# A change to a kernel

A Trainium2 kernel in raw Bass. Each change is traced through the code before it is run; then its result is given, and at the end why.

## The inputs

The reference program's inputs, by name, type and shape:

~~~text
L0_attn_u: float32 [4, 2048, 512]
L0_attn_W_omega: float32 [64, 512]
L0_attn_b_omega: float32 [64]
L0_attn_W_zeta: float32 [64, 512]
L0_attn_b_zeta: float32 [64]
L0_attn_W_B: float32 [128, 512]
L0_attn_b_B: float32 [128]
L0_attn_C: float32 [512, 128]
L0_attn_D_mat: float32 [512, 512]
L0_ffn_W_r: float32 [512, 512]
L0_ffn_W_k: float32 [512, 512]
L0_ffn_W_v: float32 [512, 512]
L0_ffn_mu_r: float32 [512]
L0_ffn_mu_k: float32 [512]
L0_c: float32 [4, 512]
L0_wmod: float32 [512, 3072]
~~~

## The kernel

This version passes the check below. Parts that the changes do not touch are left out, as marked.

~~~python
from contextlib import ExitStack
import numpy as np
import concourse.bass as bass
from concourse import mybir
F32 = mybir.dt.float32
F32R = mybir.dt.float32r
ALU = mybir.AluOpType
ACT = mybir.ActivationFunctionType
B, T, D, M = 4, 2048, 512, 64
P = 128
KC = D // P
CHUNK, UNIT, HALF = 512, 256, 256
CPB = T // CHUNK
UPB = T // UNIT
NCHUNK, NUNIT = B * CPB, B * UPB
TPU, TPC = UNIT // P, CHUNK // P
LEVELS = HALF.bit_length() - 1
DT, OMEGA_MIN, OMEGA_MAX, EPS, GATE_MIN = 0.01, 1e-4, 100.0, 1e-5, 0.25
EXP_CAP = 1e30
A_R, A_K, B_R, B_K, SHIFT, FIRST_R, FIRST_K, NTAB = 0, 4, 8, 12, 16, 20, 24, 28
STEP_NEG_ABS, STEP_COEFFS = 3, 11
STEP_TREE = STEP_COEFFS + 11 + 4 * (LEVELS - 1)
STEP_ROOTS = STEP_TREE + 8
STEPS = STEP_ROOTS + 3 * (LEVELS - 1) + 5
EVEN_SOLO, ODD_SOLO = 20, 8
SPLIT_LEVEL = 3
EDGES = 3 + 5 * (UPB - 1)
def build(nc, d):
    ctx = ExitStack()
    with ctx:
        def sb(name, shape, dt=F32):
            return ctx.enter_context(nc.sbuf_tensor(name, shape, dt))
        def sem(name):
            return ctx.enter_context(nc.semaphore(name))
# ... lines 35 to 61 left out
        h_full = sb("h_full", [P, KC, CHUNK])
# ... lines 63 to 69 left out
        xn2 = sb("xn2", [P, TPU, D])
        last_n = sb("last_n", [P, KC])
# ... lines 72 to 93 left out
        def banks(name):
            return ctx.enter_context(nc.psum_tensor(name, [P, 2, 512], F32))
        ps_kr, ps_tv, ps_pt, ps_cd = banks("ps_kr"), banks("ps_tv"), banks("ps_pt"), banks("ps_cd")
# ... lines 97 to 116 left out
        s_xn1 = sem("s_xn1")
        s_t1 = sem("s_t1")
        s_h = sem("s_h")
        s_h_hi, s_h_lo = sem("s_h_hi"), sem("s_h_lo")
# ... lines 121 to 135 left out
        s_t2 = sem("s_t2")
        s_prev = sem("s_prev")
        s_edge = sem("s_edge")
        s_mix = sem("s_mix")
# ... lines 140 to 153 left out
        def mod_piece(v):
            return d["wmod"][:, v * D:(v + 1) * D].rearrange("(k p) n -> p k n", p=P)
        def weight_piece(name):
            return d[name].rearrange("(k p) n -> p k n", p=P)
        PIECES = {"sa": 0, "ca": 1, "proj": 2, "wc": 3, "wd": 0, "ga": 1, "sb": 2, "gb": 1, "wr": 2, "cb": 0,
                  "wv": 1, "wk": 0}
        MOD_PART = {"sa": 0, "ca": 1, "ga": 2, "sb": 3, "cb": 4, "gb": 5}
        MODS = [p for p in PIECES if p in MOD_PART]
        WEIGHTS = {"proj": proj, "wd": wd, "wc": wc, "wk": wk, "wr": wr, "wv": wv}
        CUTS = [p for p in PIECES if p in WEIGHTS]
# ... lines 164 to 169 left out
        def weight_views(what):
            hi, lo = WEIGHTS[what]
            src = stage[PIECES[what]]
            if what == "wc":
                return hi[:, :], lo[:, :], src[:, 0, :]
            return hi[:, :, :], lo[:, :, :], src[:, :, 0:hi.shape[2]]
        block = ctx.enter_context(nc.Block())
        @block.sync
        def _(sp):
# ... lines 179 to 203 left out
            sp.wait_ge(s_gate, 2)
            sp.dma_start(rows[0], xn2[0:B, 0, :]).then_inc(s_rows, 16)
            sp.dma_start(rows[1], xn2[0:B, 1, :]).then_inc(s_rows, 16)
            sp.wait_ge(s_rows, 32)
            sp.dma_start(gate_a[:, :], rows[0, 0:1, :].partition_broadcast(P)).then_inc(s_gate_a, 16)
# ... lines 209 to 213 left out
            def slots(b, last):
                for s in range(UPB):
                    u = b * UPB + s
                    if s == 6 and not last:
                        sp.wait_ge(s_gated, (b + 1) * (UPB * TPU))
                        sp.dma_start(gate_a[:, :], rows[0, bass.ds(b + 1, 1), :].partition_broadcast(P))\
                          .then_inc(s_gate_a, 16)
                    if not (last and s + 3 >= UPB):
                        sp.wait_ge(s_stored, u * 16 + 16)
                        sp.dma_start(x2[:, (s + 3) % 4], x_units[u + 3]).then_inc(s_x2in[(s + 3) % 4], 16)
                    if s % 2 == 0 and not (last and s // 2 + 3 >= CPB):
                        q = b * CPB + s // 2 + 3
                        sp.wait_ge(s_t1, q * KC)
                        sp.dma_start(x_in[:, :, :], x_rows[q]).then_inc(s_xin, 16)
                    sp.wait_ge(s_out, u * TPU + 2 * TPU)
                    sp.dma_start(out_units[u], x2[:, s % 4]).then_inc(s_stored, 16)
                if not last:
                    sp.dma_start(gate_b[:, :], rows[1, bass.ds(b + 1, 1), :].partition_broadcast(P))\
                      .then_inc(s_gate_b, 16)
# ... lines 233 to 237 left out
        def _(pe):
            def product(out, act, weight, acc0=True, acc1=True):
                n = len(act[0])
                mm = None
                for a, w in ((0, 0), (0, 1), (1, 0)):
                    for k in range(n):
                        mm = pe.matmul(out, act[a][k], weight[w][k],
                                       start=acc0 and a == 0 and w == 0 and k == 0,
                                       stop=acc1 and a == 1 and k == n - 1)
                return mm
            def t1_blocks(q, ks):
                for k in ks:
                    for i in range(TPC):
                        mm = pe.transpose(ps_pt[:, k % 2, i * P:(i + 1) * P],
                                          x_in[:, i, k * P:(k + 1) * P], ident[:, :])
                    mm.then_inc(s_t1, 1)
            def projections(q, par):
                pe.wait_ge(s_h_hi, q * KC + KC)
                pe.wait_ge(s_h_lo, q * KC + KC)
                for m in range(2):
                    product(ps_pt[:, m, :],
                            [[proj[w][:, k, m * P:(m + 1) * P] for k in range(KC)] for w in range(2)],
                            [[h[par][w][:, k, :] for k in range(KC)] for w in range(2)]).then_inc(s_p, 1)
            def h_part(s, banks, tiles=range(TPU)):
                par, at = (s // 2) % 2, (s % 2) * UNIT
                for i in tiles:
                    t = slice(at + i * P, at + (i + 1) * P)
                    product(banks[:, i, :], [[h[par][w][:, k, t] for k in range(KC)] for w in range(2)],
                            [[wd[w][:, k, :] for k in range(KC)] for w in range(2)], acc1=False)
            def states_part(s, banks, tiles=range(TPU)):
                for i in tiles:
                    t = slice((s % 2) * UNIT + i * P, (s % 2) * UNIT + (i + 1) * P)
                    product(banks[:, i, :], [[xss[w][:, t]] for w in range(2)],
                            [[wc[w][:, :]] for w in range(2)], acc0=False).then_inc(s_cd, 1)
            def t2_blocks(u):
                pe.wait_ge(s_xn2, u * TPU + TPU)
                for k in range(KC):
                    for i in range(TPU):
                        at = (k % 2) * UNIT + i * P
                        mm = pe.transpose(ps_tv[:, k // 2, at:at + P], xn2[:, i, k * P:(k + 1) * P],
                                          ident[:, :])
                    mm.then_inc(s_t2, 1)
            def modulation(what):
                n = MODS.index(what)
                pe.wait_ge(s_stage[PIECES[what]], LANDED[what])
                if n >= 2:
                    pe.wait_ge(s_row, n - 1)
                w = stage[PIECES[what]]
                for k in range(KC):
                    mm = pe.matmul(ps_cd[0:B, n % 2, :], silu_c[:, k, :], w[:, k, :],
                                   start=(k == 0), stop=(k == KC - 1))
                mm.then_inc(s_mod, 1)
            def row_to_columns(what, n):
                pe.wait_ge(s_row, MODS.index(what) + 1)
                if n >= 2:
                    pe.wait_ge(s_tab_h, 1)
                for k in range(KC):
                    mm = pe.transpose(ps_tv[:, n % 2, k * B:(k + 1) * B], rt[0:B, n % 2, k * P:(k + 1) * P],
                                      ident[0:B, 0:B])
                mm.then_inc(s_cols, 1)
            def transposed_in(q):
                pe.wait_ge(s_xn1, TPC * (q + 1))
                t1_blocks(q, (0, 1))
                for k in (2, 3):
                    pe.wait_ge(s_h, q * KC + k - 1)
                    t1_blocks(q, (k,))
            pe.wait_ge(s_const, 64)
            pe.wait_ge(s_silu, 2)
            modulation("sa")
            modulation("ca")
            row_to_columns("sa", 0)
            row_to_columns("ca", 1)
            transposed_in(0)
            modulation("ga")
            modulation("sb")
            pe.wait_ge(s_h, KC)
            pe.wait_ge(s_cut, CUTS.index("proj") + 1)
            projections(0, 0)
            modulation("gb")
            pe.wait_ge(s_pev, 1)
            transposed_in(1)
            modulation("cb")
            row_to_columns("sb", 2)
            row_to_columns("cb", 3)
            pe.wait_ge(s_h, 2 * KC)
            projections(1, 1)
            pe.wait_ge(s_cut, CUTS.index("wd") + 1)
            pe.wait_ge(s_row, len(MODS))
            h_part(0, ps_cd)
            h_part(1, ps_kr)
            pe.wait_ge(s_xs_hi, 1)
            pe.wait_ge(s_xs_lo, 1)
            states_part(0, ps_cd)
            states_part(1, ps_kr)
            pe.wait_ge(s_pev, 2)
            transposed_in(2)
            pe.wait_ge(s_tab_m, 1)
            t2_blocks(0)
            def k_product(u):
                pe.wait_ge(s_mix_hi[0], u * 2 + 2)
                pe.wait_ge(s_mix_lo[0], u * 2 + 2)
                pe.wait_ge(s_rt, u * TPU + TPU)
                for m in range(KC):
                    mm = product(ps_kr[:, m // 2, (m % 2) * UNIT:(m % 2 + 1) * UNIT],
                                 [[wk[w][:, k, m * P:(m + 1) * P] for k in range(KC)] for w in range(2)],
                                 [[mixs[0][w][:, k, :] for k in range(KC)] for w in range(2)])
                    if m % 2:
                        mm.then_inc(s_k, 1)
            def r_product(u):
                pe.wait_ge(s_mix_hi[1], u * 2 + 2)
                pe.wait_ge(s_mix_lo[1], u * 2 + 2)
                pe.wait_ge(s_relu, u * 2 + 2)
                for i in range(TPU):
                    product(ps_kr[:, i, :],
                            [[mixs[1][w][:, k, i * P:(i + 1) * P] for k in range(KC)] for w in range(2)],
                            [[wr[w][:, k, :] for k in range(KC)] for w in range(2)]).then_inc(s_r, 1)
            def v_product(u, mixes_before):
                pe.wait_ge(s_kk_hi, u * 2 + 2)
                pe.wait_ge(s_kk_lo, u * 2 + 2)
                if mixes_before:
                    pe.wait_ge(s_mix, u * 2 * KC + 4 * KC)
                else:
                    pe.wait_ge(s_rv, u * TPU + TPU)
                for i in range(TPU):
                    product(ps_tv[:, i, :],
                            [[kks[w][:, k, i * P:(i + 1) * P] for k in range(KC)] for w in range(2)],
                            [[wv[w][:, k, :] for k in range(KC)] for w in range(2)]).then_inc(s_v, 1)
            def slots(b, last):
                for s in range(UPB):
                    u, q = b * UPB + s, b * CPB + s // 2
                    t1 = s % 2 == 1 and not (last and s // 2 + 3 >= CPB)
                    if s == 0:
                        pe.wait_ge(s_cut, len(CUTS))
                        pe.wait_ge(s_gated, 2 * TPU)
                    k_product(u)
                    if t1:
                        pe.wait_ge(s_xn1, q * TPC + 4 * TPC)
                        pe.wait_ge(s_pev, q + 3)
                        t1_blocks(q + 3, (0, 1))
                    t2 = not (last and s + 1 >= UPB)
                    cd = not (last and s + 2 >= UPB)
                    if t2 and (s % 2 == 0 or not cd):
                        pe.wait_ge(s_rv, u * TPU + TPU)
                        t2_blocks(u + 1)
                    if s % 2 == 0:
                        if not (last and s // 2 + 2 >= CPB):
                            pe.wait_ge(s_h, q * KC + 3 * KC)
                            projections(q + 2, (s // 2) % 2)
                        r_product(u)
                    if cd:
                        pe.wait_ge(s_gated, u * TPU + 2 * TPU)
                        place = (s + 2) % UPB
                        if s % 2 == 0:
                            h_part(place, ps_cd)
                            pe.wait_ge(s_xs_hi, q + 2)
                            pe.wait_ge(s_xs_lo, q + 2)
                            states_part(place, ps_cd)
                        else:
                            h_part(place, ps_cd, (0,))
                            states_part(place, ps_cd, (0,))
                            pe.wait_ge(s_rv, u * TPU + TPU)
                            t2_blocks(u + 1)
                            h_part(place, ps_cd, (1,))
                            states_part(place, ps_cd, (1,))
                    if t1:
                        for k in (2, 3):
                            pe.wait_ge(s_h, q * KC + 3 * KC + k - 1)
                            t1_blocks(q + 3, (k,))
                    if s % 2 == 1:
                        r_product(u)
                    v_product(u, not (last and s + 1 >= UPB))
# ... lines 409 to 412 left out
        def _(act):
            def h_blocks(q, ks):
                for k in ks:
                    act.wait_ge(s_t1, q * KC + k + 1)
                    act.activation(h_full[:, k, :], ps_pt[:, k % 2, :], ACT.Identity,
                                   bias=cur_h[:, KC + k:KC + k + 1], scale=cur_h[:, k:k + 1]).then_inc(s_h, 1)
            def squares(x, neg_mean, out, count, s_sq):
                for i in range(out.shape[1]):
                    if i >= 2:
                        act.wait_ge(s_sq, count + i - 1)
                    act.activation(square_out[:, i % 2, :], x[:, i, :], ACT.Square, bias=neg_mean[:, i:i + 1],
                                   accum_out=out[:, i:i + 1]).then_inc(s_sq, 1)
            def statistics1(q):
                act.wait_ge(s_xin, q * 16 + 16)
                for i in range(TPC):
                    act.activation(x_in[:, i, :], x_in[:, i, :], ACT.Identity, accum_out=sum1[:, i:i + 1])\
                       .then_inc(s_sum1, 1)
                act.wait_ge(s_sum1, q * TPC + TPC)
                act.activation(neg_mean1[:, :], sum1[:, :], ACT.Identity, scale=-1.0 / D).then_inc(s_mean1, 1)
                act.wait_ge(s_mean1, q + 1)
                squares(x_in, neg_mean1, sq1, q * TPC, s_sq1)
            def statistics2(b, s):
                u = b * UPB + s
                act.wait_ge(s_x2, u * TPU + TPU)
                act.activation(neg_mean2[:, :], sum2[:, :], ACT.Identity, scale=-1.0 / D).then_inc(s_mean2, 1)
                act.wait_ge(s_mean2, u + 1)
                squares(x2[:, s % 4], neg_mean2, sq2, u * TPU, s_sq2)
            def projections_out(q):
                act.wait_ge(s_p, q * 2 + 2)
                for half in range(2):
                    to, cols = slice(half * M, half * M + M), slice(half * HALF, (half + 1) * HALF)
                    act.activation(om[to, :], ps_pt[0:M, 0, cols], ACT.Identity)
                    act.activation(ze[to, :], ps_pt[M:2 * M, 0, cols], ACT.Identity)
                    act.activation(f0[to, 0, :], ps_pt[0:M, 1, cols], ACT.Identity)
                    mm = act.activation(f0[to, 1, :], ps_pt[M:2 * M, 1, cols], ACT.Identity)
                mm.then_inc(s_pev, 1)
            def softplus_parts(q):
                act.wait_ge(s_pev, q + 1)
                act.activation(ze[:, :], ze[:, :], ACT.Exp, bias=scan_bias[:, 1:2]).then_inc(s_zexp, 1)
                act.wait_ge(s_rec, q * STEPS + STEP_NEG_ABS)
                act.activation(om_exp[:, :], om_exp[:, :], ACT.Exp).then_inc(s_wexp, 1)
                act.wait_ge(s_wexp, q + 1)
                act.activation(om_exp[:, :], om_exp[:, :], ACT.Ln, bias=1.0).then_inc(s_softln, 1)
            def states_out(q, first):
                act.wait_ge(s_rec, q * STEPS + STEPS)
                if not first:
                    act.wait_ge(s_xs_hi, q)
                    act.wait_ge(s_xs_lo, q)
                for half in range(2):
                    frm, cols = slice(half * M, half * M + M), slice(half * HALF, (half + 1) * HALF)
                    act.activation(xs[0:M, cols], state[frm, 0, 1:HALF + 1], ACT.Identity)
                    mm = act.activation(xs[M:2 * M, cols], state[frm, 1, 1:HALF + 1], ACT.Identity, scale=DT)
                mm.then_inc(s_xs, 1)
            def shifted(u, first):
                if not first:
                    for n in range(2):
                        act.wait_ge(s_mix_hi[n], u * 2)
                        act.wait_ge(s_mix_lo[n], u * 2)
                for j in range(2):
                    act.wait_ge(s_t2, u * KC + 2 * j + 2)
                    for n, beta in ((0, B_K), (1, B_R)):
                        for c in range(2):
                            k = 2 * j + c
                            mm = act.activation(mix[n][:, k, 1:UNIT], ps_tv[:, j, c * UNIT:(c + 1) * UNIT - 1],
                                                ACT.Identity, bias=cur_m[:, SHIFT + k:SHIFT + k + 1],
                                                scale=cur_m[:, beta + k:beta + k + 1])
                    mm.then_inc(s_prev, 1)
            def weight_high(what):
                act.wait_ge(s_stage[PIECES[what]], LANDED[what])
                hi, _, src = weight_views(what)
                act.activation(hi, src, ACT.Identity).then_inc(s_cut_hi, 1)
            def row_out(what, row):
                act.wait_ge(s_mod, MODS.index(what) + 1)
                act.activation(row, ps_cd[0:B, MODS.index(what) % 2, :], ACT.Identity).then_inc(s_row, 1)
            act.sem_inc(s_rt, TPU)
            act.wait_ge(s_const, 64)
            act.activation(silu_c[:, :, :], c_in[:, :, :], ACT.Exp, scale=-1.0).then_inc(s_silu, 1)
            statistics1(0)
            weight_high("proj")
            row_out("sa", rt[0:B, 0, :])
            row_out("ca", rt[0:B, 1, :])
            act.wait_ge(s_cur_h, 1)
            h_blocks(0, range(KC))
            weight_high("wc")
            weight_high("wd")
            row_out("ga", xn2[0:B, 0, :])
            act.wait_ge(s_cols, 2)
            row_out("sb", rt[0:B, 0, :])
            projections_out(0)
            softplus_parts(0)
            statistics1(1)
            row_out("gb", xn2[0:B, 1, :])
            act.wait_ge(s_h_hi, KC)
            act.wait_ge(s_h_lo, KC)
            h_blocks(1, range(KC))
            row_out("cb", rt[0:B, 1, :])
            weight_high("wr")
            weight_high("wv")
            weight_high("wk")
            statistics1(2)
            states_out(0, True)
            projections_out(1)
            softplus_parts(1)
            act.wait_ge(s_h_hi, 2 * KC)
            act.wait_ge(s_h_lo, 2 * KC)
            h_blocks(2, range(KC))
            statistics2(0, 0)
            act.wait_ge(s_cur_m, 1)
            act.wait_ge(s_cut, len(CUTS))
            shifted(0, True)
            act.wait_ge(s_xn2, TPU)
            statistics2(0, 1)
            def slots(b, last):
                for s in range(UPB):
                    u = b * UPB + s
                    q = b * CPB + s // 2
                    act.wait_ge(s_rv, u * TPU + TPU)
                    for i in range(2):
                        act.wait_ge(s_k, u * 2 + i + 1)
                        act.activation(kk[:, i, :], ps_kr[:, i, :], ACT.Relu).then_inc(s_relu, 1)
                    for i in range(2):
                        act.wait_ge(s_relu, u * 2 + i + 1)
                        act.activation(kk[:, i, :], kk[:, i, :], ACT.Square).then_inc(s_kk, 1)
                    t1 = s % 2 == 1 and not (last and s // 2 + 3 >= CPB)
                    if t1:
                        if s // 2 + 3 == CPB:
                            act.wait_ge(s_cur_h, b + 2)
                        act.wait_ge(s_h_hi, q * KC + 3 * KC)
                        act.wait_ge(s_h_lo, q * KC + 3 * KC)
                        h_blocks(q + 3, (0, 1))
                    if not (last and s + 1 >= UPB):
                        if s + 1 == UPB:
                            act.wait_ge(s_cur_m, b + 2)
                        shifted(u + 1, False)
                    if s % 2 == 0 and not (last and s + 2 >= UPB):
                        states_out(q + 1, False)
                    p = s % 2 == 0 and not (last and s // 2 + 2 >= CPB)
                    if p:
                        projections_out(q + 2)
                    if t1:
                        h_blocks(q + 3, (2, 3))
                    if s % 2 == 1 and not (last and s + 2 >= UPB):
                        statistics2(b + (s + 2) // UPB, (s + 2) % UPB)
                    act.wait_ge(s_out, u * TPU + TPU)
                    for i in range(TPU):
                        act.wait_ge(s_r, u * TPU + i + 1)
                        act.activation(rt[:, i, :], ps_kr[:, i, :], ACT.Tanh, scale=0.5).then_inc(s_rt, 1)
                    if p:
                        softplus_parts(q + 2)
                    if s % 2 == 0 and not (last and s // 2 + 3 >= CPB):
                        statistics1(q + 3)
                    if s % 2 == 0 and not (last and s + 2 >= UPB):
                        statistics2(b + (s + 2) // UPB, (s + 2) % UPB)
            with act.Fori(0, B - 1) as b:
                slots(b, False)
            slots(B - 1, True)
        @block.vector
        def _(dve):
            def normalise(q):
                dve.wait_ge(s_rstd1, q + 1)
                for i in range(TPC):
                    dve.tensor_scalar(x_in[:, i, :], x_in[:, i, :], neg_mean1[:, i:i + 1], rstd1[:, i:i + 1],
                                      ALU.add, ALU.mult).then_inc(s_xn1, 1)
                    yield
            def h_high(q, par):
                if not (isinstance(q, int) and q < 2):
                    dve.wait_ge(s_cd, q * TPC - TPC)
                for k in range(KC):
                    dve.wait_ge(s_h, q * KC + k + 1)
                    dve.tensor_copy(h[par][0][:, k, :], h_full[:, k, :]).then_inc(s_h_hi, 1)
                    yield
            def states_high(q):
                dve.wait_ge(s_xs, q + 1)
                dve.tensor_copy(xss[0][:, :], xs[:, :]).then_inc(s_xs_hi, 1)
            def new_columns(b, table, cur, s_cur):
                dve.tensor_copy(cur[:, :], table[:, b, :] if isinstance(b, int)
                                else table[:, bass.ds(b, 1), :].rearrange("p a n -> p (a n)")).then_inc(s_cur, 1)
            def mixes(b, s, first):
                u = b * UPB + s
                at = b * EDGES + (0 if s == 0 else 3 + 5 * (s - 1))
                if s == 0:
                    dve.wait_ge(s_cur_m, b + 1)
                if not first:
                    for n in range(2):
                        dve.wait_ge(s_mix_lo[n], u * 2)
                cols = [mix[n][:, :, 0] for n in range(2)]
                if s == 0:
                    dve.tensor_copy(cols[0], cur_m[:, FIRST_K:FIRST_K + KC]).then_inc(s_edge, 1)
                    dve.tensor_copy(cols[1], cur_m[:, FIRST_R:FIRST_R + KC]).then_inc(s_edge, 1)
                    n_edges = 3
                else:
                    dve.tensor_tensor(cols[0], last_n[:, :], cur_m[:, B_K:B_K + KC], ALU.mult).then_inc(s_edge, 1)
                    dve.tensor_tensor(cols[1], last_n[:, :], cur_m[:, B_R:B_R + KC], ALU.mult).then_inc(s_edge, 1)
                    yield
                    for n in range(2):
                        dve.wait_ge(s_edge, at + n + 1)
                        dve.tensor_tensor(cols[n], cols[n], cur_m[:, SHIFT:SHIFT + KC], ALU.add).then_inc(s_edge, 1)
                    n_edges = 5
                yield
                dve.wait_ge(s_edge, at + n_edges - 1)
                for j in range(2):
                    dve.wait_ge(s_prev, u * 2 + j + 1)
                    if j == 1:
                        dve.tensor_copy(last_n[:, :],
                                        ps_tv[:, :, :].rearrange("p a (c t) -> p (a c) t", c=2)[:, :, UNIT - 1])\
                           .then_inc(s_edge, 1)
                        yield
                    for n, alpha in ((0, A_K), (1, A_R)):
                        for c in range(2):
                            k = 2 * j + c
                            dve.scalar_tensor_tensor(mix[n][:, k, :], ps_tv[:, j, c * UNIT:(c + 1) * UNIT],
                                                     cur_m[:, alpha + k:alpha + k + 1], mix[n][:, k, :],
                                                     ALU.mult, ALU.add).then_inc(s_mix, 1)
                            yield
                    yield from mix_high(u, 0, j, first)
            def mix_high(u, n, j, first):
                if j == 0 and not first:
                    dve.wait_ge((s_k, s_r)[n], u * 2)
                dve.wait_ge(s_mix, u * 2 * KC + KC * j + 2 * n + 2)
                dve.tensor_copy(mixs[n][0][:, 2 * j:2 * j + 2, :], mix[n][:, 2 * j:2 * j + 2, :])\
                   .then_inc(s_mix_hi[n], 1)
                yield
            def mix_r_high(u, first):
                for j in range(2):
                    yield from mix_high(u, 1, j, first)
            def residual(b, s, first, banks=ps_cd, gated=xn2):
                u = b * UPB + s
                r = s % 4
                if s == 0:
                    dve.wait_ge(s_gate_a, b * 16 + 16)
                if not first:
                    dve.wait_ge(s_t2, u * KC)
                for i in range(TPU):
                    dve.wait_ge(s_cd, u * TPU + i + 1)
                    dve.tensor_tensor(gated[:, i, :], banks[:, i, :], gate_a[:, :], ALU.mult).then_inc(s_gated, 1)
                    yield
                dve.wait_ge(s_x2in[r], b * (UPB // 4 * 16) + s // 4 * 16 + 16)
                for i in range(TPU):
                    dve.wait_ge(s_gated, u * TPU + i + 1)
                    dve.scalar_tensor_tensor(x2[:, r, i, :], gated[:, i, :], 1.0, x2[:, r, i, :], ALU.mult, ALU.add,
                                             accum_out=sum2[:, i:i + 1]).then_inc(s_x2, 1)
                    yield
            def normalise2(b, s):
                u = b * UPB + s
                dve.wait_ge(s_rstd2, u + 1)
                for i in range(TPU):
                    dve.tensor_scalar(xn2[:, i, :], x2[:, s % 4, i, :], neg_mean2[:, i:i + 1], rstd2[:, i:i + 1],
                                      ALU.add, ALU.mult).then_inc(s_xn2, 1)
                    yield
            def k_high(u):
                for i in range(2):
                    dve.wait_ge(s_kk, u * 2 + i + 1)
                    dve.tensor_copy(kks[0][:, 2 * i:2 * i + 2, :],
                                    kk[:, i, :].rearrange("p (c t) -> p c t", c=2)).then_inc(s_kk_hi, 1)
                    yield
            def output(b, s):
# ... lines 669 to 671 left out
                for i in range(TPU):
                    dve.wait_ge(s_v, u * TPU + i + 1)
                    dve.wait_ge(s_rt, u * TPU + TPU + i + 1)
                    dve.scalar_tensor_tensor(rt[:, i, :], rt[:, i, :], 1.0, ps_tv[:, i, :], ALU.add, ALU.mult)\
                       .then_inc(s_rv, 1)
                    yield
# ... lines 678 to 681 left out
            def tmp(t, *shape):
                n = int(np.prod(shape))
                if len(shape) == 3:
                    return t[:, 0:n].rearrange("p (a b c) -> p a b c", a=shape[0], b=shape[1])
                return t[:, 0:n].rearrange("p (a b) -> p a b", a=shape[0])
            def push_down(q, n, after, low, high):
                for l in range(high - 1, low - 1, -1):
# ... lines 689 to 692 left out
                    if l == 0:
# ... lines 694 to 700 left out
                        after(n + 1)
                        dve.tensor_tensor(r[:, 0, :], frm[:, 0, :], tmp0[:, 0:c], ALU.subtract).then_inc(s_rec, 1)
                        yield
                        after(n + 3)
# ... lines 705 to 724 left out
            def recurrence_up(q, s, first_of_all):
                base = q * STEPS
                def after(n):
                    dve.wait_ge(s_rec, base + n)
# ... lines 729 to 779 left out
                after(n + 2)
                dve.tensor_tensor(r[:, 0, :], f1[:, 0, :], hf, ALU.subtract).then_inc(s_rec, 1)
                yield
                after(n + 4)
# ... lines 784 to 844 left out
            def recurrence_down(q):
                def after(n):
                    dve.wait_ge(s_rec, q * STEPS + n)
                yield from push_down(q, STEP_ROOTS + 3 * (LEVELS - SPLIT_LEVEL), after, 0, SPLIT_LEVEL)
            def recurrence(q, s, first_of_all):
                yield from recurrence_up(q, s, first_of_all)
                yield from recurrence_down(q)
            def run(*steps):
                for g in steps:
                    for _ in g:
                        pass
            def take(steps, count):
                for _ in range(count):
                    next(steps, None)
            def beside(steps, main, per):
                for _ in main:
                    take(steps, per)
            prep = [0]
            def then(ins):
                prep[0] += 1
                ins.then_inc(s_prep, 1)
            def after_prep():
                dve.wait_ge(s_prep, prep[0])
            def columns(n, out, add):
                dve.wait_ge(s_cols, n + 1)
                src = ps_tv[:, n % 2, 0:KC * B].rearrange("p (k b) -> p b k", k=KC)
                return dve.tensor_scalar(out, src, add, None, ALU.add)
            def gate(what, row, factor):
                g, sign, size = xn2[0:B, row, :], kk[0:B, 0, :], kk[0:B, 1, :]
                dve.wait_ge(s_row, MODS.index(what) + 1)
                after_prep()
                then(dve.tensor_scalar(sign, g, 0.0, 2.0, ALU.is_ge, ALU.mult))
                then(dve.scalar_tensor_tensor(size, g, -1.0, g, ALU.mult, ALU.max))
                yield
                after_prep()
                then(dve.tensor_scalar(size, size, GATE_MIN, None, ALU.max))
                then(dve.tensor_scalar(sign, sign, -1.0, factor, ALU.add, ALU.mult))
                yield
                after_prep()
                then(dve.tensor_tensor(g, sign, size, ALU.mult))
                yield
                after_prep()
                dve.sem_inc(s_gate, 1)
            def mixer_table():
                shift = tab_m[:, :, SHIFT:SHIFT + KC]
                then(dve.tensor_scalar(one_minus_mu[:, :, :], mu[:, :, :], -1.0, 1.0, ALU.mult, ALU.add))
                then(columns(2, shift, 0.0))
                then(columns(3, cb1[:, :, :], 1.0))
                yield
                after_prep()
                for at, a, col in ((A_R, cb1, mu[:, 0:1, :]), (A_K, cb1, mu[:, 1:2, :]),
                                   (B_R, cb1, one_minus_mu[:, 0:1, :]), (B_K, cb1, one_minus_mu[:, 1:2, :]),
                                   (FIRST_R, None, mu[:, 0:1, :]), (FIRST_K, None, mu[:, 1:2, :])):
                    src = shift if a is None else a[:, :, :]
                    then(dve.tensor_tensor(tab_m[:, :, at:at + KC], src, col.broadcast_to([P, B, KC]), ALU.mult))
                    yield
                after_prep()
                dve.sem_inc(s_tab_m, 1)
                new_columns(0, tab_m, cur_m, s_cur_m)
                yield
            dve.sem_inc(s_rv, TPU)
            dve.sem_inc(s_out, TPU)
            dve.wait_ge(s_silu, 1)
            then(dve.tensor_scalar(silu_c[:, :, :], silu_c[:, :, :], EXP_CAP, 1.0, ALU.min, ALU.add))
            after_prep()
            then(dve.reciprocal(silu_c[:, :, :], silu_c[:, :, :]))
            dve.wait_ge(s_const, 64)
            after_prep()
            dve.tensor_tensor(silu_c[:, :, :], silu_c[:, :, :], c_in[:, :, :], ALU.mult).then_inc(s_silu, 1)
            run(normalise(0))
            then(columns(0, tab_h[:, :, KC:2 * KC], 0.0))
            columns(1, tab_h[:, :, 0:KC], 1.0).then_inc(s_tab_h, 1)
            after_prep()
            dve.wait_ge(s_tab_h, 1)
            new_columns(0, tab_h, cur_h, s_cur_h)
            run(h_high(0, 0))
            first, second = recurrence(0, 0, True), recurrence_up(1, 1, False)
            take(first, 5)
            for main, per in ((gate("ga", 0, 1.0), 3), (normalise(1), 3), (gate("gb", 1, 0.5), 3), (h_high(1, 1), 3),
                              (mixer_table(), 3), (normalise(2), 3)):
                beside(first, main, per)
            run(first)
            states_high(0)
            take(second, 12)
            beside(second, residual(0, 0, True, ps_cd), 1)
            take(second, 6)
            dve.wait_ge(s_mean2, 1)
            beside(second, residual(0, 1, True, ps_kr, rt), 1)
            beside(second, normalise2(0, 0), 1)
            beside(second, h_high(2, 0), 1)
            dve.wait_ge(s_cut, len(CUTS))
            beside(second, mixes(0, 0, True), 1)
            run(mix_r_high(0, True))
            beside(second, normalise2(0, 1), 2)
            run(second)
            def slots(b, last):
                up = iter(())
                for s in range(UPB):
                    u, q = b * UPB + s, b * CPB + s // 2
                    next_mix = not (last and s + 1 >= UPB)
                    next_cd = not (last and s + 2 >= UPB)
                    next_unit = (b + (s + 1) // UPB, (s + 1) % UPB)
                    cd_unit = (b + (s + 2) // UPB, (s + 2) % UPB)
                    if s + 1 == UPB and not last:
                        new_columns(b + 1, tab_m, cur_m, s_cur_m)
                    mix_steps = mixes(*next_unit, False) if next_mix else iter(())
                    if s % 2 == 0:
                        down = recurrence_down(q + 1) if next_cd else iter(())
                        take(down, 10)
                        beside(down, k_high(u), 2)
                        run(down)
                        take(mix_steps, 7)
                        if next_cd:
                            states_high(q + 1)
                        run(mix_steps)
                        if not (last and s // 2 + 2 >= CPB):
                            up = recurrence_up(q + 2, (s // 2 + 2) % CPB, False)
                        take(up, EVEN_SOLO)
                        if next_mix:
                            beside(up, mix_r_high(u + 1, False), 1)
                        if next_cd:
                            beside(up, residual(*cd_unit, False), 2)
                        if not (last and s // 2 + 3 >= CPB):
                            beside(up, normalise(q + 3), 1)
                        if next_cd:
                            beside(up, normalise2(*cd_unit), 1)
                        beside(up, output(b, s), 1)
                    else:
                        if s // 2 + 3 == CPB and not last:
                            new_columns(b + 1, tab_h, cur_h, s_cur_h)
                        take(up, ODD_SOLO)
                        beside(up, k_high(u), 2)
                        beside(up, mix_steps, 1)
                        if next_cd:
                            beside(up, residual(*cd_unit, False), 2)
                        if not (last and s // 2 + 3 >= CPB):
                            beside(up, h_high(q + 3, (s // 2 + 3) % 2), 1)
                        if next_cd:
                            beside(up, normalise2(*cd_unit), 1)
                        if next_mix:
                            beside(up, mix_r_high(u + 1, False), 1)
                        beside(up, output(b, s), 2)
                        run(up)
            with dve.Fori(0, B - 1) as b:
                slots(b, False)
            slots(B - 1, True)
        @block.gpsimd
        def _(pool):
            def low(out, full, high, s_low):
                pool.tensor_tensor(out, full, high.bitcast(F32), ALU.subtract).then_inc(s_low, 1)
            def rstd_of(sq, var, rstd, index, s_sq, s_var, s_rstd):
                n = sq.shape[1]
                pool.wait_ge(s_sq, index * n + n)
                pool.tensor_tensor(var[:, :], sq[:, :], inv_d[:, 0:n], ALU.mult).then_inc(s_var, 1)
                pool.wait_ge(s_var, index * 2 + 1)
                pool.tensor_tensor(var[:, :], var[:, :], eps[:, 0:n], ALU.add).then_inc(s_var, 1)
                pool.wait_ge(s_var, index * 2 + 2)
                pool.tensor_tensor(rstd[:, :], var[:, :], minus_half[:, 0:n], ALU.pow).then_inc(s_rstd, 1)
            def rstd1_of(q):
                rstd_of(sq1, var1, rstd1, q, s_sq1, s_var1, s_rstd1)
            def rstd2_of(u):
                rstd_of(sq2, var2, rstd2, u, s_sq2, s_var2, s_rstd2)
            def h_low(q, par):
                for k in range(KC):
                    pool.wait_ge(s_h_hi, q * KC + k + 1)
                    low(h[par][1][:, k, :], h_full[:, k, :], h[par][0][:, k, :], s_h_lo)
            def states_low(q):
                pool.wait_ge(s_xs_hi, q + 1)
                low(xss[1][:, :], xs[:, :], xss[0][:, :], s_xs_lo)
            def mix_low(u, n):
                for j in range(2):
                    k = slice(2 * j, 2 * j + 2)
                    pool.wait_ge(s_mix_hi[n], u * 2 + j + 1)
                    low(mixs[n][1][:, k, :], mix[n][:, k, :], mixs[n][0][:, k, :], s_mix_lo[n])
            def add_output(u, place):
                for i in range(TPU):
                    pool.wait_ge(s_rvg, u * TPU + i + 1)
                    pool.tensor_tensor(x2[:, place, i, :], x2[:, place, i, :], rt[:, i, :], ALU.add).then_inc(s_out, 1)
            def k_low(u):
                for i in range(2):
                    pool.wait_ge(s_kk_hi, u * 2 + i + 1)
                    k = slice(2 * i, 2 * i + 2)
                    low(kks[1][:, k, :], kk[:, i, :].rearrange("p (c t) -> p c t", c=2), kks[0][:, k, :], s_kk_lo)
            for c, value in ((inv_d, 1.0 / D), (eps, EPS), (minus_half, -0.5)):
                pool.memset(c[:, :], value).then_inc(s_pool_const, 1)
            pool.wait_ge(s_pool_const, 3)
            def weight_low(what):
                pool.wait_ge(s_cut_hi, CUTS.index(what) + 1)
                hi, lo, src = weight_views(what)
                pool.tensor_tensor(lo, src, hi.bitcast(F32), ALU.subtract).then_inc(s_cut, 1)
            rstd1_of(0)
            weight_low("proj")
            h_low(0, 0)
            weight_low("wc")
            weight_low("wd")
            rstd1_of(1)
            h_low(1, 1)
            weight_low("wr")
            weight_low("wv")
            weight_low("wk")
            rstd1_of(2)
            states_low(0)
            rstd2_of(0)
            mix_low(0, 0)
            h_low(2, 0)
            mix_low(0, 1)
            rstd2_of(1)
            def slots(b, last):
                for s in range(UPB):
                    u, q = b * UPB + s, b * CPB + s // 2
                    next_mix, next_cd = not (last and s + 1 >= UPB), not (last and s + 2 >= UPB)
                    k_low(u)
                    if next_mix:
                        mix_low(u + 1, 0)
                    if s % 2 == 0:
                        if next_cd:
                            states_low(q + 1)
                        if next_mix:
                            mix_low(u + 1, 1)
                        if not (last and s // 2 + 3 >= CPB):
                            rstd1_of(q + 3)
                        if next_cd:
                            rstd2_of(u + 2)
                    else:
                        if next_cd:
                            rstd2_of(u + 2)
                        if not (last and s // 2 + 3 >= CPB):
                            h_low(q + 3, (s // 2 + 3) % 2)
                        if next_mix:
                            mix_low(u + 1, 1)
                    add_output(u, s % 4)
            with pool.Fori(0, B - 1) as b:
                slots(b, False)
            slots(B - 1, True)
def kernel(**inputs):
    import concourse.bacc as bacc
    from concourse.bass_utils import run_bass_kernel_spmd
    def a(name):
        return np.asarray(inputs["L0_" + name])
    def t(w):
        return np.ascontiguousarray(w.T)
    b_b = a("attn_b_B")
    arrays = {
# ... lines 1088 to 1090 left out
        "scan_bias": np.ascontiguousarray(np.stack(
            [np.tile(v, 2) for v in (a("attn_b_omega"), a("attn_b_zeta"), b_b[:M], b_b[M:])], axis=1)),
# ... lines 1093 to 1101 left out
    dram = {k: nc.dram_tensor(f"in_{k}", v.shape, F32, kind="ExternalInput").ap() for k, v in arrays.items()}
    dram["gate_rows"] = nc.dram_tensor("gate_rows", [2, B, D], F32, kind="Internal").ap()
    dram["out"] = nc.dram_tensor("out", [B * T, D], F32, kind="ExternalOutput").ap()
# ... lines 1105 to 1108 left out
~~~

## The check

Each version is built for the chip and then run in the instruction-level simulator with its race detector on. The run must end, and the outputs must be finite and agree with the reference within bounds. A version can fail by a data race, a semaphore race, a deadlock, NaN or inf, wrong values, a read of memory that it has not written, or a refusal by the build. The simulator fills memory that was never written with NaN and refuses most reads of bytes that still belong to an earlier tile.

## Change 1, to the kernel above

~~~diff
--- before.py
+++ after.py
@@ -295,9 +295,7 @@
                     mm = pe.transpose(ps_tv[:, n % 2, k * B:(k + 1) * B], rt[0:B, n % 2, k * P:(k + 1) * P],
                                       ident[0:B, 0:B])
                 mm.then_inc(s_cols, 1)
-            def transposed_in(q):
-                pe.wait_ge(s_xn1, TPC * (q + 1))
-                t1_blocks(q, (0, 1))
+            def rest_transposed_in(q):
                 for k in (2, 3):
                     pe.wait_ge(s_h, q * KC + k - 1)
                     t1_blocks(q, (k,))
@@ -305,17 +303,21 @@
             pe.wait_ge(s_silu, 2)
             modulation("sa")
             modulation("ca")
+            pe.wait_ge(s_xn1, TPC)
+            t1_blocks(0, (0, 1))
             row_to_columns("sa", 0)
             row_to_columns("ca", 1)
-            transposed_in(0)
-            modulation("ga")
-            modulation("sb")
+            rest_transposed_in(0)
             pe.wait_ge(s_h, KC)
             pe.wait_ge(s_cut, CUTS.index("proj") + 1)
             projections(0, 0)
+            modulation("ga")
+            modulation("sb")
             modulation("gb")
             pe.wait_ge(s_pev, 1)
-            transposed_in(1)
+            pe.wait_ge(s_xn1, 2 * TPC)
+            t1_blocks(1, (0, 1))
+            rest_transposed_in(1)
             modulation("cb")
             row_to_columns("sb", 2)
             row_to_columns("cb", 3)
@@ -330,9 +332,11 @@
             states_part(0, ps_cd)
             states_part(1, ps_kr)
             pe.wait_ge(s_pev, 2)
-            transposed_in(2)
+            pe.wait_ge(s_xn1, 3 * TPC)
+            t1_blocks(2, (0, 1))
             pe.wait_ge(s_tab_m, 1)
             t2_blocks(0)
+            rest_transposed_in(2)
             def k_product(u):
                 pe.wait_ge(s_mix_hi[0], u * 2 + 2)
                 pe.wait_ge(s_mix_lo[0], u * 2 + 2)
@@ -468,15 +472,15 @@
                     for n in range(2):
                         act.wait_ge(s_mix_hi[n], u * 2)
                         act.wait_ge(s_mix_lo[n], u * 2)
-                for j in range(2):
-                    act.wait_ge(s_t2, u * KC + 2 * j + 2)
-                    for n, beta in ((0, B_K), (1, B_R)):
+                for n, beta in ((0, B_K), (1, B_R)):
+                    for j in range(2):
+                        act.wait_ge(s_t2, u * KC + 2 * j + 2)
                         for c in range(2):
                             k = 2 * j + c
                             mm = act.activation(mix[n][:, k, 1:UNIT], ps_tv[:, j, c * UNIT:(c + 1) * UNIT - 1],
                                                 ACT.Identity, bias=cur_m[:, SHIFT + k:SHIFT + k + 1],
                                                 scale=cur_m[:, beta + k:beta + k + 1])
-                    mm.then_inc(s_prev, 1)
+                        mm.then_inc(s_prev, 1)
             def weight_high(what):
                 act.wait_ge(s_stage[PIECES[what]], LANDED[what])
                 hi, _, src = weight_views(what)
@@ -495,13 +499,13 @@
             h_blocks(0, range(KC))
             weight_high("wc")
             weight_high("wd")
+            projections_out(0)
+            softplus_parts(0)
             row_out("ga", xn2[0:B, 0, :])
             act.wait_ge(s_cols, 2)
             row_out("sb", rt[0:B, 0, :])
-            projections_out(0)
-            softplus_parts(0)
+            row_out("gb", xn2[0:B, 1, :])
             statistics1(1)
-            row_out("gb", xn2[0:B, 1, :])
             act.wait_ge(s_h_hi, KC)
             act.wait_ge(s_h_lo, KC)
             h_blocks(1, range(KC))
@@ -512,14 +516,15 @@
             statistics1(2)
             states_out(0, True)
             projections_out(1)
+            statistics2(0, 0)
             softplus_parts(1)
             act.wait_ge(s_h_hi, 2 * KC)
             act.wait_ge(s_h_lo, 2 * KC)
-            h_blocks(2, range(KC))
-            statistics2(0, 0)
+            h_blocks(2, (0, 1))
             act.wait_ge(s_cur_m, 1)
             act.wait_ge(s_cut, len(CUTS))
             shifted(0, True)
+            h_blocks(2, (2, 3))
             act.wait_ge(s_xn2, TPU)
             statistics2(0, 1)
             def slots(b, last):
@@ -610,25 +615,26 @@
                     n_edges = 5
                 yield
                 dve.wait_ge(s_edge, at + n_edges - 1)
-                for j in range(2):
-                    dve.wait_ge(s_prev, u * 2 + j + 1)
-                    if j == 1:
-                        dve.tensor_copy(last_n[:, :],
-                                        ps_tv[:, :, :].rearrange("p a (c t) -> p (a c) t", c=2)[:, :, UNIT - 1])\
-                           .then_inc(s_edge, 1)
-                        yield
-                    for n, alpha in ((0, A_K), (1, A_R)):
+                for n, alpha in ((0, A_K), (1, A_R)):
+                    for j in range(2):
+                        dve.wait_ge(s_prev, u * 4 + 2 * n + j + 1)
                         for c in range(2):
                             k = 2 * j + c
                             dve.scalar_tensor_tensor(mix[n][:, k, :], ps_tv[:, j, c * UNIT:(c + 1) * UNIT],
                                                      cur_m[:, alpha + k:alpha + k + 1], mix[n][:, k, :],
                                                      ALU.mult, ALU.add).then_inc(s_mix, 1)
                             yield
-                    yield from mix_high(u, 0, j, first)
+                        if n == 0:
+                            yield from mix_high(u, 0, j, first)
+                        elif j == 0:
+                            dve.tensor_copy(last_n[:, :],
+                                            ps_tv[:, :, :].rearrange("p a (c t) -> p (a c) t", c=2)[:, :, UNIT - 1])\
+                               .then_inc(s_edge, 1)
+                            yield
             def mix_high(u, n, j, first):
                 if j == 0 and not first:
                     dve.wait_ge((s_k, s_r)[n], u * 2)
-                dve.wait_ge(s_mix, u * 2 * KC + KC * j + 2 * n + 2)
+                dve.wait_ge(s_mix, u * 2 * KC + KC * n + 2 * j + 2)
                 dve.tensor_copy(mixs[n][0][:, 2 * j:2 * j + 2, :], mix[n][:, 2 * j:2 * j + 2, :])\
                    .then_inc(s_mix_hi[n], 1)
                 yield
@@ -918,23 +924,29 @@
             dve.wait_ge(s_tab_h, 1)
             new_columns(0, tab_h, cur_h, s_cur_h)
             run(h_high(0, 0))
+            for k in (2, 3):
+                dve.wait_ge(s_h_hi, k + 1)
+                dve.tensor_tensor(h[0][1][:, k, :], h_full[:, k, :], h[0][0][:, k, :].bitcast(F32), ALU.subtract)\
+                   .then_inc(s_h_lo, 1)
             first, second = recurrence(0, 0, True), recurrence_up(1, 1, False)
-            take(first, 5)
-            for main, per in ((gate("ga", 0, 1.0), 3), (normalise(1), 3), (gate("gb", 1, 0.5), 3), (h_high(1, 1), 3),
-                              (mixer_table(), 3), (normalise(2), 3)):
-                beside(first, main, per)
+            take(first, 12)
+            beside(first, gate("ga", 0, 1.0), 3)
+            beside(first, gate("gb", 1, 0.5), 3)
+            beside(first, normalise(1), 1)
+            take(first, 12)
+            beside(first, h_high(1, 1), 2)
+            beside(first, mixer_table(), 3)
             run(first)
             states_high(0)
-            take(second, 12)
-            beside(second, residual(0, 0, True, ps_cd), 1)
-            take(second, 6)
+            run(normalise(2))
+            take(second, 2)
+            run(residual(0, 0, True))
             dve.wait_ge(s_mean2, 1)
             beside(second, residual(0, 1, True, ps_kr, rt), 1)
             beside(second, normalise2(0, 0), 1)
-            beside(second, h_high(2, 0), 1)
             dve.wait_ge(s_cut, len(CUTS))
             beside(second, mixes(0, 0, True), 1)
-            run(mix_r_high(0, True))
+            run(mix_r_high(0, True), h_high(2, 0))
             beside(second, normalise2(0, 1), 2)
             run(second)
             def slots(b, last):
@@ -1004,8 +1016,8 @@
                 rstd_of(sq1, var1, rstd1, q, s_sq1, s_var1, s_rstd1)
             def rstd2_of(u):
                 rstd_of(sq2, var2, rstd2, u, s_sq2, s_var2, s_rstd2)
-            def h_low(q, par):
-                for k in range(KC):
+            def h_low(q, par, ks=range(KC)):
+                for k in ks:
                     pool.wait_ge(s_h_hi, q * KC + k + 1)
                     low(h[par][1][:, k, :], h_full[:, k, :], h[par][0][:, k, :], s_h_lo)
             def states_low(q):
@@ -1034,7 +1046,7 @@
                 pool.tensor_tensor(lo, src, hi.bitcast(F32), ALU.subtract).then_inc(s_cut, 1)
             rstd1_of(0)
             weight_low("proj")
-            h_low(0, 0)
+            h_low(0, 0, (0, 1))
             weight_low("wc")
             weight_low("wd")
             rstd1_of(1)
@@ -1046,8 +1058,8 @@
             states_low(0)
             rstd2_of(0)
             mix_low(0, 0)
+            mix_low(0, 1)
             h_low(2, 0)
-            mix_low(0, 1)
             rstd2_of(1)
             def slots(b, last):
                 for s in range(UPB):
~~~

### Trace

1. The diff, hunk by hunk.
- PE preamble: `transposed_in` is split into `t1_blocks(q, (0, 1))` and `rest_transposed_in`; `row_to_columns` moves between them for q=0; modulations ga and sb move behind `projections(0, 0)`; `t2_blocks(0)` moves before the rest of q=2. Touches ps_pt, ps_tv, ps_cd, s_t1, s_cols, s_mod.
- `shifted`: the loops become n outer, j inner, with one `s_prev` increment per (n, j). Touches ps_tv banks 0 and 1, mix.
- ACT preamble: `projections_out(0)` and `softplus_parts(0)` before row ga; row gb before `statistics1(1)`; `statistics2(0, 0)` before `softplus_parts(1)`; `h_blocks(2, ...)` split around `shifted(0, True)`.
- `mixes` and `mix_high`: the same loop swap, new `s_prev` and `s_mix` values, and the `last_n` copy moved after (n=1, j=0).
- DVE preamble: DVE computes h low parts k=2,3 of q=0 and increments `s_h_lo`; interleaving is retuned.
- Pool: `h_low` takes `ks`; `mix_low(0, 1)` moves before `h_low(2, 0)`.

2. PE preamble. `t1_blocks(0, (0, 1))` waits `s_xn1` ≥ 4, raised by `normalise(0)`, which DVE runs before it waits on `s_cols`. Both `row_to_columns` need `s_row` 1 and 2, which ACT raises before waiting `s_cur_h`. `rest_transposed_in(0)` needs `s_h` ≥ 1 and 2, which follow `s_cur_h`, which follows `s_cols` 2, already issued. No cycle. `modulation("ga")` is n=2 and waits `s_row` ≥ 1; sb waits 2; gb waits 3, which is row ga, out after `softplus_parts(0)`. That softplus waits `s_rec` ≥ 3, and DVE issues those steps in `take(first, 12)` before `gate("ga")`. Modulation order and cut order are unchanged, so the printed staging counts still match; the sync loads themselves are left out.

3. `s_h_lo` with two incrementing engines. Pool adds 2 for k=0,1, DVE adds 2 for k=2,3. Can a wait for 4 be met by another mix? The next Pool increments belong to q=1 and need `s_h_hi` ≥ 5, hence `s_h` ≥ 5, hence ACT past `act.wait_ge(s_h_lo, KC)`. So exactly these four meet it. DVE waits `s_h_hi` k+1 before reading its own high part, and `h_full` is not rewritten until that ACT wait. Both inputs are SBUF tensors starting at partition 0, legal for VectorE.

4. ACT and DVE around unit 0. `statistics2(0, 0)` waits `s_x2` ≥ 2, from `run(residual(0, 0, True))`, which follows `take(second, 2)`. Could those two steps need `softplus_parts(1)`, now behind `statistics2`? The opening of `recurrence_up` is left out; `STEP_NEG_ABS` = 3 steps precede what softplus itself waits for, so steps that feed it are plausible, but no printed line settles it. The rest: residual(0,0) needs `s_cd` 2, from states_part(0) after `states_high(0)` and Pool `states_low(0)`; then `s_mean2`, residual(0,1), rstd2, normalise2(0,0), `t2_blocks(0)`, `shifted(0)`. `h_blocks(2, (0, 1))` needs `s_t1` 10, issued before `t2_blocks(0)`; `rest_transposed_in(2)` needs `s_h` 9 and 10, available; `h_high(2, 0)` needs `s_h` 12, after shifted. Pool now takes `mix_low(0, 1)` before `h_low(2, 0)`, matching DVE's `run(mix_r_high(0, True), h_high(2, 0))`. No cycle appears in printed lines.

5. Counts in `mixes`. Each unit gives 4 `s_prev`. DVE waits `u * 4 + 2 * n + j + 1`: u=0 gives 1, 2, 3, 4; u=5 gives 21 to 24; u=31 gives 125 to 128. ACT increments in the same (n, j) order. `s_mix` rises n-major: (0,0)→2, (0,1)→4, (1,0)→6, (1,1)→8, and `KC * n + 2 * j + 2` gives 2, 4, 6, 8. `v_product` still waits for all eight of the next unit. `s_edge` remains 3 or 5 per unit. The `last_n` copy precedes the (1,1) operations whose `s_mix` 8 `mix_r_high` waits for, before the next `mixes` reads `last_n`. `take(mix_steps, 7)` reaches (0,1) and needs only two `s_prev`, with `shifted` ahead of `states_out` on ACT.

6. Banks in the same loops. `ps_tv` is `[P, 2, 512]` F32, so index j is one 2 KiB bank. Before the change ACT read bank 0 four times, incremented, read bank 1 four times, incremented. DVE read bank 0 after the first increment while ACT was on bank 1, and bank 1 and `last_n` after ACT had finished both. Now ACT reads bank 0 (n=0), bank 1 (n=0), bank 0 (n=1), bank 1 (n=1). Does any line hold ACT's third pass until DVE has finished bank 0?

7. ACT's waits inside `shifted` are `s_mix_hi`, `s_mix_lo` at the start (none for u=0) and `s_t2`, which PE already raised. Nothing waits on `s_mix` or any other DVE progress. DVE, after `s_prev` ≥ 1, issues `dve.scalar_tensor_tensor(mix[n][:, k, :], ps_tv[:, j, ...` for bank 0, two instructions of 256 columns, followed by `mix_high` with a wait and a copy. In the preamble `beside` adds recurrence steps between them, and the slots can delay DVE further. ACT meanwhile runs two reads of bank 1 and goes on to (n=1, j=0), reading bank 0. The DVE read of bank 0 and this ACT read are unordered, over all 128 partitions.

8. The `last_n` copy is sharper. DVE issues it after the (1,0) operations, having waited only for `s_prev` ≥ `u * 4 + 3`. Its source `ps_tv[:, :, :]...[:, :, UNIT - 1]` spans both banks. ACT's (n=1, j=1) reads of bank 1 signal only the fourth increment, which DVE waits for afterwards. So a bank 1 read on DVE has no order with ACT's bank 1 reads. The DVE (0,1) reads, held only by `s_prev` ≥ 2, stand the same way.

9. Are two reads a hazard? The Trainium skill's PSUM page says every pairing of two different engines on one bank and 32-partition quadrant collides, ScalarE read with VectorE read included, disjoint columns too, and that nothing arbitrates. Different banks are clean, which is what the old j-outer order kept. The data itself is only read in both, so values alone would not show it in a model without collisions; a detector treating bank conflicts as races would.

10. Remaining places. `xn2` reuse by `normalise2(0, 1)` comes after DVE saw `s_prev` ≥ 2, hence `s_t2` ≥ 4. `h[0]` reuse in `h_high(2, 0)` waits `s_cd` 4. Gate rows in `xn2` are read by the DMAs before `s_gate_a` allows the residual to overwrite them. `projections_out(1)` still follows `s_rec` = STEPS. These close.

11. Weighing. The unordered ACT and DVE reads of one `ps_tv` bank recur in every unit, starting with unit 0, and no printed wait separates them. The lesser doubts are the unseen first two steps of the recurrence and whether a read against a read is reported. The forecast is a PSUM bank conflict in `shifted` against `mixes`.

Verdict before the run: it fails with a data race (chance of passing: 22 in 100).

### Result

The version failed with a data race.

~~~text
PsumBankConflict: PSUM bank conflict (core 0): DVE READ(ps_tv) and the earlier Activation READ(ps_tv) both use PSUM bank 2, partitions 0-31, and nothing orders them: the earlier instruction is Activation instruction #85 and engine DVE is only synchronized with Activation instructions through #81.
Prior Instruction I-3463 : ACT Activation out=[dt.float32@mix_full_set+1281:[[2048, 128], [1, 255]]] in=[dt.float32@ps_tv_set+256:[[1024, 128], [1, 255]], dt.float32@cur_m_set+17:[[28, 128], [1, 1]], dt.float32@cur_m_set+9:[[28, 128], [1, 1]], 0] func=ActivationFunctionType.Identity  update:S[s_prev]++1
Current Instruction I-4828 : DVE TensorScalarPtr wait:S[s_prev]>=1 out=[dt.float32@mix_full_set:[[2048, 128], [1, 256]]] in=[dt.float32@ps_tv_set:[[1024, 128], [1, 256]], dt.float32@cur_m_set+4:[[28, 128], [1, 1]], dt.float32@mix_full_set:[[2048, 128], [1, 256]]] op0=AluOpType.mult reverse0=False op1=AluOpType.add reverse1=False apply_transpose=False is_tensor_scalar_addr=False is_scalar_tensor_tensor=True is_tensor_tensor_scan=False negate_second_output=False  update:S[s_mix]++1
~~~

## Trying a fix

Steps 7 and 8 found it. Activation #85, writing mix offset 1281 with scale cur_m 9, is (n=1, j=0, c=1); the DVE read is (n=0, j=0, c=0). `s_prev` 1 covers only #81. Bank 2 is `ps_tv` index 0. The `last_n` copy needs a cure too.

~~~diff
--- before.py
+++ after.py
@@ -476,4 +476,6 @@
                     for j in range(2):
                         act.wait_ge(s_t2, u * KC + 2 * j + 2)
+                        if n == 1:
+                            act.wait_ge(s_mix, u * 2 * KC + 2 * j + 2)
                         for c in range(2):
                             k = 2 * j + c
@@ -619,4 +621,9 @@
                     for j in range(2):
                         dve.wait_ge(s_prev, u * 4 + 2 * n + j + 1)
+                        if n == 1 and j == 1:
+                            dve.tensor_copy(last_n[:, :],
+                                            ps_tv[:, :, :].rearrange("p a (c t) -> p (a c) t", c=2)[:, :, UNIT - 1])\
+                               .then_inc(s_edge, 1)
+                            yield
                         for c in range(2):
                             k = 2 * j + c
@@ -627,9 +634,4 @@
                         if n == 0:
                             yield from mix_high(u, 0, j, first)
-                        elif j == 0:
-                            dve.tensor_copy(last_n[:, :],
-                                            ps_tv[:, :, :].rearrange("p a (c t) -> p (a c) t", c=2)[:, :, UNIT - 1])\
-                               .then_inc(s_edge, 1)
-                            yield
             def mix_high(u, n, j, first):
                 if j == 0 and not first:
~~~

ACT's second pass over each bank now follows DVE's first through `s_mix` counts 2 and 4, and `last_n` is copied after `s_prev` 4. The K-first order stays. The new ACT wait risks a cycle: before `states_high`, `take(mix_steps, 7)` issues exactly the four K products that ACT needs, so none appears. Left-out recurrence waits, and later units never reached by the failing run, remain the doubt. Chance of passing: 82 in 100.

The patched version passed the check.

The run confirms that the pair in the message and the other `ps_tv` pairs are ordered; the patched version was not run on a chip. It cures the fault and keeps the K-first order on both engines. It gives up ACT's freedom to run ahead: each R pass over a bank now waits for DVE's two K products there. The `last_n` copy needed a cure other than the ACT wait, namely its move behind the unit's fourth `s_prev` count; no run tested that move alone.

## Why change 1 failed

Rule, from the message and the PSUM page: two engines in one PSUM bank and quadrant must be ordered, two reads included.

Before the change, one `mm.then_inc(s_prev, 1)` followed all four ACT reads of a bank, and ACT did not come back to it within the unit. That single count was enough for DVE.

A chip would be harmed wherever the reads overlap: the page measures ScalarE-read against VectorE-read raising `PSUM_COLLISION`, with mostly wrong data in the readers. This kernel on a chip: not run.

The trace in hindsight. Steps 6 and 7 decided it; their "bank 0" is index 0 of `ps_tv`, physical bank 2. Step 7's "Nothing waits on `s_mix` or any other DVE progress" is too wide: after unit 0 the entry wait on `s_mix_hi` is on a DVE count, though only on that of the units before, so it does not order the third pass. The counts in step 5 recompute: `s_prev` 21 to 24 for u=5, `s_mix` 2, 4, 6, 8.

Step 8's further pairs, the `last_n` copy and the (0,1) reads against ACT's (1,1) reads, are real by the same waits but not reported. In the patched version the copy follows ACT's last read, and ACT's (1,1) reads follow DVE's (0,1) reads.

Steps 9 and 11 left open whether two reads are reported: they are. Step 4 left open whether the unseen recurrence opening deadlocks with `statistics2(0, 0)` moved; the patched version keeps that order and passes, so it does not. Step 2's softplus claim also rested partly on left-out lines, and its "printed staging counts" are not printed: the values of `LANDED` are left out.

To carry over. When one engine signals another to use a PSUM bank and quadrant, check that the increment follows its own last access there, or that any return to it waits for the other engine, and count two unordered reads by the two engines as a conflict.
